# A change to a kernel

A Trainium2 kernel in raw Bass. Each change is traced through the code before it is run; then its result is given, and at the end why.

## The inputs

From the reference program:

~~~python
kernel_name = 'mk_xattn_ffn_d1_seqx_r8_b5b2c8'
~~~

The reference program's inputs, by name, type and shape:

~~~text
x: float32 [8, 128, 512]
ctx_4096: float32 [8, 128, 512]
pos_BxS2: int32 [8, 128]
mask_BxSxS2_ik0: int32 [8, 128, 128]
L0_xattn_Wq: float32 [512, 4096]
L0_xattn_Wk: float32 [512, 1024]
L0_xattn_Wv: float32 [512, 1024]
L0_xattn_Wo: float32 [4096, 512]
L0_ffn_router_weight: float32 [64, 512]
L0_ffn_router_bias: float32 [64]
L0_ffn_expert_bias: float32 [64, 512]
~~~

## The kernel

This version passes the check below. Parts that the changes do not touch are left out, as marked.

~~~python
from contextlib import ExitStack
import numpy as np
import concourse.bass as bass
from concourse import mybir
F32 = mybir.dt.float32
F32R = mybir.dt.float32r
BF16 = mybir.dt.bfloat16
I32 = mybir.dt.int32
ALU = mybir.AluOpType
ACT = mybir.ActivationFunctionType
X_AXIS = mybir.AxisListType.X
B, S, E = 8, 128, 512
KV, GH, D = 8, 4, 128
NX, TOP = 64, 8
MAX_POS, THETA = 512, 10000.0
EPS = 1e-5
SCALE = float(D) ** -0.5
MASKED = -(2.0**100)
P = 128
W = 512
C = E // P
T = B * S
HALF = D // 2
HB = W // S
NH = T // W
KB = KV // GH
STEPS = KV * B
QT = KV * NH * GH
AHEAD = 7
FIRST = 2
U_K = 0
U_V = U_K + KV * NH
U_Q = U_V + KB * B
X_AFTER = 5
KEYS = [(0, 0), (1, 0), (0, 1), (1, 1)] + [(g, half) for g in range(2, KV) for half in range(NH)]
RA, RB = 2, 4
A_Q = KV
B_O = KB * C
FF = 4
WK = 4
def xattn_ffn(nc, x, ctx, pos, mask, rope, wq, wk, wv, wo, router, router_bias, expert_bias, out):
    with ExitStack() as stack:
        kib = 1024
        base = -(-nc.sbuf_base // 32) * 32
        def at(name, cols, dt, offset, parts=P):
            return nc.alloc_sbuf_tensor_at(name, [parts] + cols, dt, offset=base + int(offset * kib))
        def bank(name):
            return stack.enter_context(nc.psum_tensor(name, [P, W], F32))
        def sem(name):
            return stack.enter_context(nc.semaphore(name))
        xT_hi = at("xT_hi", [C, T], F32R, 0)
        xT_lo = at("xT_lo", [C, T], F32R, 16)
        resid = at("resid", [B, E], F32, 32)
# ... lines 54 to 58 left out
        table = at("table", [B, 2 * D], F32, 90)
        mask_in = at("mask_in", [B, S], I32, 98)
        ctx_in = at("ctx_in", [C, T], F32, 74)
        ff_x = at("ff_x", [FF, E], F32, 58)
        ff_xT = at("ff_xT", [E], F32, 66)
        ff_out = at("ff_out", [2, E], F32, 68)
        ff_exp = at("ff_exp", [NX], F32, 72)
        ff_prob = at("ff_prob", [NX], F32, 72.25)
        ff_rest = at("ff_rest", [NX], F32, 72.5)
        ff_kept = at("ff_kept", [NX], F32, 72.75)
        ff_keptT = at("ff_keptT", [S], F32, 73, NX)
        wv_hi = [at("wv0_hi", [C, W], F32R, 122), at("wv1_hi", [C, W], F32R, 138)]
        wv_lo = [at("wv0_lo", [C, W], F32R, 130), at("wv1_lo", [C, W], F32R, 146)]
        wq_hi = at("wq_hi", [GH, C, D], F32R, 122)
# ... lines 73 to 90 left out
        x_norm = at("x_norm", [2, E], F32, 198)
        ident = at("ident", [P], F32, 202)
        routerT = at("routerT", [C, NX], F32, 202.5)
        ebias = at("ebias", [E], F32, 203.5, NX)
        ones = at("ones", [P], F32, 206.75, 1)
        rbias = at("rbias", [NX], F32, 205.5, 1)
        pos_in = at("pos_in", [B], I32, 205.75)
        pos_wrap = at("pos_wrap", [B], F32, 205.8125)
        pos_sum = at("pos_sum", [B], F32, 205.875)
# ... lines 100 to 104 left out
        power = at("power", [B], F32, 206.3125)
# ... lines 106 to 108 left out
        ff_stats = at("ff_stats", [6], F32, 206.4375)
        ff_mv = at("ff_mv", [2], F32, 206.46875)
        ff_var = at("ff_var", [1], F32, 206.5)
        ff_rstd = at("ff_rstd", [1], F32, 206.53125)
        ff_negmax = at("ff_negmax", [1], F32, 206.5625)
        ff_sum = at("ff_sum", [1], F32, 206.59375)
        ff_rsum = at("ff_rsum", [1], F32, 206.625)
        ff_top = at("ff_top", [TOP], F32, 206.65625)
        ff_wsum = at("ff_wsum", [2], F32, 206.6875)
        warm = at("warm", [1], F32, 206.71875)
        assert base + int(207.25 * kib) <= nc.sbuf_usable_end
        proj = [bank("proj0"), bank("proj1")]
        score = [bank("score0"), bank("score1")]
        probT = bank("probT")
        attnT = bank("attnT")
        outp = [bank("outp0"), bank("outp1")]
        key_banks = proj + outp
        table_bank = [score[0], score[1], probT, attnT]
        mixes = [[(proj[1], slice(0, E))]] * (B - 2) + [[(score[1], slice(0, E))],
                                                        [(score[0], slice(0, E // 2)), (probT, slice(E // 2, E))]]
        x_bank = [probT, attnT]
        dma_a = [sem(f"dma_a{i}") for i in range(RA)]
        dma_b = [sem(f"dma_b{i}") for i in range(RB)]
# ... lines 132 to 140 left out
        ones_done = sem("ones_done")
# ... lines 142 to 159 left out
        proj_free = sem("proj_free")
# ... lines 161 to 175 left out
        pt_lo = sem("pt_lo")
# ... lines 177 to 182 left out
        acc_done = sem("acc_done")
        f_stats = sem("f_stats")
        f_mv = sem("f_mv")
        f_var = sem("f_var")
        f_rstd = sem("f_rstd")
        f_x = sem("f_x")
        f_xT = sem("f_xT")
        f_xTs = sem("f_xTs")
        f_logit = sem("f_logit")
        f_max = sem("f_max")
        f_exp = sem("f_exp")
        f_rsum = sem("f_rsum")
        f_prob = sem("f_prob")
        f_top = sem("f_top")
        f_rest = sem("f_rest")
        f_kept = sem("f_kept")
        f_wsum = sem("f_wsum")
        f_keptT = sem("f_keptT")
        f_keptTs = sem("f_keptTs")
        f_mix = sem("f_mix")
        f_scaled = sem("f_scaled")
        f_added = sem("f_added")
        f_out = sem("f_out")
        def projection_bank(u):
            return key_banks[u % len(key_banks)] if u < U_V else proj[u % 2]
        block = stack.enter_context(nc.Block())
        def wait_ring(eng, sems, r, ring):
            r0, g, per = r if isinstance(r, tuple) else (r, 0, 0)
            eng.wait_ge(sems[r0 % ring], 16 * (r0 // ring + 1) + g * (16 * per // ring))
        def heads(tile):
            return tile.rearrange("p (h k) -> p h k", h=GH)
        def chunks(tile):
            return tile.rearrange("p (c k) -> p c k", c=C)
        @block.sync
        def _(sp):
            def load_wo(g, h):
                sp.wait_ge(b_lo, B_O - RB + h + 1 + g * GH)
                sp.dma_start(ring_b[:, h, :], wo[bass.ds(g * (GH * D) + h * D, D), :]).then_inc(dma_b[h % RB], 16)
            def load_wq(g, h):
                sp.wait_ge(a_lo, A_Q - RA + h + 1 + g * GH)
                sp.dma_start(ring_a[:, h % RA, :], wq[bass.ds(g * (GH * P) + h * P, P), :]).then_inc(dma_a[h % RA], 16)
            def load_wv(i):
                half, c = i // C, i % C
                sp.dma_start(ring_b[:, i % RB, :], wv[c * P:(c + 1) * P, half * W:(half + 1) * W]).then_inc(dma_b[i % RB], 16)
            for half in range(NH):
                sp.dma_start(ring_a[:, half, :], wk[half]).then_inc(dma_a[half], 16)
                for c in range(C):
                    cols = slice(half * W, (half + 1) * W)
                    sp.dma_start(ctx_in[:, c, cols], ctx[c * P:(c + 1) * P, cols]).then_inc(dma_ctx[half * C + c], 16)
            for r in range(RA, KV):
                sp.wait_ge(a_lo, r - RA + 1)
                sp.dma_start(ring_a[:, r % RA, :], wk[r]).then_inc(dma_a[r % RA], 16)
                if r == RA + 1:
                    sp.wait_ge(dma_table[B - 1], 16)
                    for half in range(NH):
                        rows = slice(half * HB, (half + 1) * HB)
                        sp.dma_start(resid[:, rows, :], x[rows].rearrange("b s e -> s b e")).then_inc(dma_x[half], 16)
                if r == RA + 2:
                    sp.dma_start(mask_in[:, :, :], mask).then_inc(dma_mask, 16)
                    sp.dma_start(routerT[:, :, :], router).then_inc(dma_router, 16)
                    sp.dma_start(ebias[:, :], expert_bias).then_inc(dma_ffn, 16)
                    sp.dma_start(rbias[:, :], router_bias.unsqueeze(0)).then_inc(dma_ffn, 16)
                if r == RA + 3:
                    for i in range(RB):
                        load_wv(i)
            for i in range(RB, KB * C):
                sp.wait_ge(b_lo, i - RB + 1)
                load_wv(i)
            load_wq(0, 0)
            load_wq(0, 1)
            for h in range(GH):
                load_wo(0, h)
            load_wq(0, 2)
            load_wq(0, 3)
            load_wq(1, 0)
            load_wq(1, 1)
            def stream(g):
                for h in range(GH):
                    load_wo(g + 1, h)
                load_wq(g + 1, 2)
                load_wq(g + 1, 3)
            with sp.Fori(0, KV - 2) as g:
                stream(g)
                load_wq(g + 2, 0)
                load_wq(g + 2, 1)
            stream(KV - 2)
            for b in range(B):
                for i, (_, cols) in enumerate(mixes[b]):
                    sp.wait_ge(f_out, b + i + 1)
                    sp.dma_start(out[b, :, cols], ff_out[:, b % 2, cols]).then_inc(dma_out[b % 2], 16)
            for i, stored in enumerate(dma_out):
                sp.wait_ge(stored, 16 * sum(len(mixes[b]) for b in range(i, B, 2)))
        @block.gpsimd
        def _(pool):
            def rotate(k, half):
                k0, g, per = k
                pool.wait_ge(rot_done, k0 + 1 + g * per)
                pool.tensor_tensor(rot[:, k0 % 2, :], rot[:, k0 % 2, :], sinT[:, half * W:(half + 1) * W],
                                   ALU.mult).then_inc(sin_done, 1)
            def lo_a(dst, hi, slot, count):
                pool.wait_ge(a_hi, count)
                pool.tensor_tensor(dst, chunks(ring_a[:, slot, :]), hi.bitcast(F32), ALU.subtract).then_inc(a_lo, 1)
            def lo_b(dst, hi, slot, count):
                pool.wait_ge(b_hi, count)
                pool.tensor_tensor(dst, ring_b[:, slot, :], hi.bitcast(F32), ALU.subtract).then_inc(b_lo, 1)
            pool.memset(ident[:, :], 0.0).then_inc(ident_done, 1)
            pool.memset(power[:, :], -0.5).then_inc(power_done, 1)
            pool.memset(ones[:, :], 1.0).then_inc(ones_done, 1)
            pool.wait_ge(ident_done, 1)
            pool.affine_select(out=ident[:, :], in_=ident[:, :], compare_op=ALU.not_equal, fill=1.0, base=0,
                               pattern=[[-1, P]], channel_multiplier=1).then_inc(ident_done, 1)
            pool.wait_ge(pos_done, 1)
            for b in range(B):
                pool.indirect_dma_start(table[:, b, :], None, rope,
# ... lines 297 to 315 left out
            def soften(p, count):
                pool.wait_ge(rsum_done, count)
                pool.tensor_tensor(probs[:, p], probs[:, p], rsum[:, p, :].unsqueeze(2).broadcast_to([P, GH, S]),
                                   ALU.mult).then_inc(soft_done, 1)
            def lo_v(g, b, first):
                n = b + g * B
                pool.wait_ge(vhi_done, n + 1)
                if not (first and b < 2):
                    pool.wait_ge(pv_done, n - 1)
                pool.tensor_tensor(v_lo[:, b % 2, :], values[:, b, bass.ds(g * D, D)], v_hi[:, b % 2, :].bitcast(F32),
                                   ALU.subtract).then_inc(vlo_done, 1)
            for j in range(AHEAD):
                rotate((KV * NH + j, 0, 0), j // GH % NH)
# ... lines 329 to 334 left out
            def step(g, b, first=False, last=False):
                n = b + g * B
                if not (first and b < 2):
                    lo_v(g, b, first)
                if not (first and b == 0) and not (last and b + AHEAD - 1 >= B):
                    rotate((KV * NH + AHEAD - 1 + b, g, B), (b + AHEAD - 1) // GH % NH)
                if b < GH and not last:
                    lo_a(wq_lo[:, b], wq_hi[:, b], b % RA, A_Q + GH + b + 1 + g * GH)
                if b == 0 and not first:
                    for h in range(GH):
                        lo_b(wo_lo[:, h, :], wo_hi[:, h, :], h, KB * C + h + 1 + g * GH)
                if last:
                    ffn(b)
                if first and b == 0:
                    lo_v(0, 1, True)
                if not (last and b + FIRST >= B):
                    soften(b % 2, n + FIRST + 1)
            def ffn(b):
                if b >= 3:
                    ffn_add(b - 3)
                if 1 <= b < B + 1:
                    ffn_rstd(b - 1)
            def ffn_rstd(b):
                pool.wait_ge(f_var, b + 1)
                if b >= 1:
                    pool.wait_ge(f_x, b)
                pool.tensor_tensor(ff_rstd[:, :], ff_var[:, :], power[:, 0:1], ALU.pow).then_inc(f_rstd, 1)
            def ffn_add(b):
                pool.wait_ge(f_scaled, b + 1)
                pool.tensor_tensor(resid[:, b, :], ff_x[:, b % FF, :], resid[:, b, :], ALU.add).then_inc(f_added, 1)
            for b in range(B):
                step(0, b, first=True)
            with pool.Fori(1, KV - 1) as g:
# ... lines 368 to 374 left out
        def _(act):
            def swap_halves(u, k):
# ... lines 377 to 381 left out
                act.activation(rot[0:HALF, k0 % 2, :], bank[HALF:P, :], ACT.Copy)
                act.activation(rot[HALF:P, k0 % 2, :], bank[0:HALF, :], ACT.Copy).then_inc(rot_done, 1)
            def hi_a(dst, slot):
                act.activation(dst, chunks(ring_a[:, slot, :]), ACT.Copy).then_inc(a_hi, 1)
            def hi_b(dst, slot):
                act.activation(dst, ring_b[:, slot, :], ACT.Copy).then_inc(b_hi, 1)
            def hi_x(b):
                act.wait_ge(x_ps, b + 1)
                act.activation(xT_hi[:, :, b * S:(b + 1) * S], chunks(x_bank[b % 2][:, :]), ACT.Copy).then_inc(x_hi, 1)
# ... lines 391 to 393 left out
            def copy_table(half):
                for kind, dst in enumerate((cosT, sinT)):
                    i = 2 * half + kind
                    act.wait_ge(table_ps, i + 1)
                    act.activation(dst[:, half * W:(half + 1) * W], table_bank[i][:, :], ACT.Copy).then_inc(table_done, 1)
# ... lines 399 to 435 left out
            def hi_v(g, b, first):
                if not (first and b < 2):
                    act.wait_ge(pv_done, b + g * B - 1)
                act.activation(v_hi[:, b % 2, :], values[:, b, bass.ds(g * D, D)], ACT.Copy).then_inc(vhi_done, 1)
# ... lines 440 to 444 left out
            def hi_wo(g, h):
                wait_ring(act, dma_b, (B_O + h, g, GH), RB)
                hi_b(wo_hi[:, h, :], h)
# ... lines 448 to 457 left out
            def step(g, b, first=False, last=False):
                n = b + g * B
                if not (first and b == 0):
                    if not (last and b + AHEAD - 1 >= B):
                        swap_halves((U_Q + AHEAD - 1 + b, g, B), KV * NH + AHEAD - 1 + b)
                    if not (first and b == 1):
                        hi_v(g, b, first)
                        hi_p(n, False)
                if b < GH and not last:
                    wait_ring(act, dma_a, (A_Q + GH + b, g, GH), RA)
                    act.wait_ge(proj_done, U_Q + GH + b + 1 + g * B)
                    hi_a(wq_hi[:, b], b % RA)
                if b == 0 and not first:
                    for h in range(GH):
                        act.wait_ge(o_done, n * GH - GH + h + 1)
                        hi_wo(g, h)
                if last:
                    ffn(b, 0)
                if not (last and b + FIRST >= B) and not (first and b == 0):
                    exps(b % 2, n + FIRST + 1)
                act.wait_ge(pv_done, n + 1)
                if not (first and b == 0):
                    act.wait_ge(o_done, n * GH)
                act.activation(oT_hi[:, :], attnT[:, :], ACT.Copy).then_inc(ot_hi, 1)
                if first and b == 0:
                    hi_v(0, 1, True)
                    hi_p(1, False)
                    exps(0, FIRST + 1)
                if last:
                    ffn(b, 1)
            def ffn(b, part):
                if part == 0 and b >= 3:
                    ffn_scale(b - 3)
                if part == 0 and b >= 2:
                    ffn_xT(b - 2)
                if part == 0 and b >= 3:
                    ffn_kept(b - 3)
                if part == 1 and b >= 2:
                    ffn_exp(b - 2)
            def ffn_xT(b):
                act.wait_ge(f_xT, b + 1)
                if b >= 1:
                    act.wait_ge(f_logit, b)
                act.activation(ff_xT[:, :], proj[0][:, :], ACT.Copy).then_inc(f_xTs, 1)
            def ffn_scale(b):
                act.wait_ge(f_wsum, b + 1)
                act.activation(ff_x[:, b % FF, :], ff_x[:, b % FF, :], ACT.Copy,
                               scale=ff_wsum[:, b % 2:b % 2 + 1]).then_inc(f_scaled, 1)
            def ffn_exp(b):
                act.wait_ge(f_max, b + 1)
                if b >= 1:
                    act.wait_ge(f_prob, b)
                act.activation(ff_exp[:, :], proj[0][:, 0:NX], ACT.Exp, bias=ff_negmax[:, :],
                               accum_out=ff_sum[:, :]).then_inc(f_exp, 1)
            def ffn_kept(b):
                act.wait_ge(f_keptT, b + 1)
                if b >= 1:
                    act.wait_ge(f_mix, b)
                act.activation(ff_keptT[:, :], mixes[b][0][0][0:NX, 0:S], ACT.Copy).then_inc(f_keptTs, 1)
            for b in range(B):
                step(0, b, first=True)
            with act.Fori(1, KV - 1) as g:
# ... lines 520 to 526 left out
            ffn_kept(B - 2)
            ffn_scale(B - 2)
            ffn_exp(B - 1)
            ffn_scale(B - 1)
            ffn_kept(B - 1)
        @block.vector
        def _(dve):
            def times_cos(u, k, g, per, dst, half):
                dve.wait_ge(rot_done, k + 1 + g * per)
                dve.tensor_tensor(dst, projection_bank(u)[:, :], cosT[:, half * W:(half + 1) * W],
                                  ALU.mult).then_inc(proj_free, 1)
            def add_rotated(u, k, g, per, dst):
                dve.wait_ge(sin_done, k + 1 + g * per)
                dve.wait_ge(proj_free, u + 1 + g * per)
                dve.tensor_tensor(dst, dst, rot[:, k % 2, :], ALU.add).then_inc(rope_done, 1)
            dve.wait_ge(dma_pos, 16)
            dve.tensor_scalar(pos_wrap[:, :], pos_in[:, :], 0.0, float(MAX_POS), ALU.is_lt, ALU.mult).then_inc(pos_wrapped, 1)
            dve.wait_ge(pos_wrapped, 1)
            dve.tensor_tensor(pos_sum[:, :], pos_in[:, :], pos_wrap[:, :], ALU.add).then_inc(pos_summed, 1)
            dve.wait_ge(pos_summed, 1)
            dve.tensor_scalar(pos_idx[:, :], pos_sum[:, :], 0.0, float(MAX_POS - 1), ALU.max, ALU.min).then_inc(pos_done, 1)
            for half in range(NH):
                dve.wait_ge(a_hi, half + 1)
                dve.tensor_tensor(wk_lo[:, half], chunks(ring_a[:, half, :]), wk_hi[:, half].bitcast(F32), ALU.subtract).then_inc(a_lo, 1)
                for c in range(C):
                    cols = slice(half * W, (half + 1) * W)
                    dve.wait_ge(ctx_hi, half * C + c + 1)
                    dve.tensor_tensor(ctxT_lo[:, c, cols], ctx_in[:, c, cols], ctxT_hi[:, c, cols].bitcast(F32),
                                      ALU.subtract).then_inc(ctx_lo, 1)
            for k, (g, half) in enumerate(KEYS):
                dst = kT[:, g, half * W:(half + 1) * W]
# ... lines 558 to 569 left out
            def copy_values(i):
                half, b = i // B, i % B
                dve.wait_ge(proj_done, U_V + i + 1)
                dve.tensor_copy(values[:, b, half * W:(half + 1) * W], proj[i % 2][:, :]).then_inc(proj_free, 1)
# ... lines 574 to 630 left out
            def accumulate(b, count, first):
                dve.wait_ge(o_done, count * GH)
                if not first:
                    dve.wait_ge(acc_done, count - B)
                dve.tensor_tensor(resid[:, b, :], resid[:, b, :], outp[b % 2][:, :], ALU.add).then_inc(acc_done, 1)
# ... lines 636 to 654 left out
            def step(g, b, first=False, last=False):
                n = b + g * B
                ahead = not (last and b + FIRST >= B)
                if ahead:
                    mask_scores(b % 2, (b + FIRST) % B, n + FIRST + 1)
                query = not (last and b + AHEAD - 1 >= B)
                if query:
                    if not (first and b + AHEAD - 1 < 2 * GH):
                        dve.wait_ge(qk_done, ((b + AHEAD - 1) // GH - 1) * GH + g * B)
                    rope_query(b + AHEAD - 1, g, 0)
                if last:
                    ffn(b, 0)
                if not (first and b == 1):
                    lo_p(n)
                if ahead:
                    row_max(b % 2, n + FIRST + 1)
                if query:
                    rope_query(b + AHEAD - 1, g, 1)
                accumulate((b - 1) % B, n, first)
                if last:
                    ffn(b, 1)
                if ahead:
                    invert_sums(b % 2, n + FIRST + 1)
                lo_o(n)
                if last:
                    ffn(b, 2)
            def ffn(b, part):
                if part == 0 and b >= 3:
                    ffn_keep(b - 3)
                if part == 1 and b >= 1:
                    ffn_stats(b - 1)
                if part == 2 and b >= 2:
                    ffn_max(b - 2)
                if part == 2 and b >= 1:
                    ffn_norm(b - 1)
                if part == 2 and b >= 3:
                    ffn_out(b - 3)
            def ffn_stats(b):
                dve.wait_ge(acc_done, B * (KV - 1) + b + 1)
                dve.bn_stats(ff_stats[:, :], resid[:, b, :]).then_inc(f_stats, 1)
                dve.wait_ge(f_stats, b + 1)
                if b >= 1:
                    dve.wait_ge(f_x, b)
                dve.bn_aggr(ff_mv[:, :], ff_stats[:, :]).then_inc(f_mv, 1)
                dve.wait_ge(f_mv, b + 1)
                if b >= 1:
                    dve.wait_ge(f_rstd, b)
                dve.tensor_scalar(ff_var[:, :], ff_mv[:, 1:2], EPS, None, ALU.add).then_inc(f_var, 1)
            def ffn_norm(b):
                dve.wait_ge(f_rstd, b + 1)
                if b >= FF:
                    dve.wait_ge(f_xT, b - FF + 1)
                    dve.wait_ge(f_added, b - FF + 1)
                dve.tensor_scalar(ff_x[:, b % FF, :], resid[:, b, :], ff_mv[:, 0:1], ff_rstd[:, :],
                                  ALU.subtract, ALU.mult).then_inc(f_x, 1)
            def ffn_max(b):
                dve.wait_ge(f_logit, b + 1)
                if b >= 1:
                    dve.wait_ge(f_exp, b)
                dve.tensor_reduce(ff_negmax[:, :], proj[0][:, 0:NX], X_AXIS, ALU.max, negate=True).then_inc(f_max, 1)
            def ffn_keep(b):
                dve.wait_ge(f_exp, b + 1)
                dve.reciprocal(ff_rsum[:, :], ff_sum[:, :]).then_inc(f_rsum, 1)
                dve.wait_ge(f_rsum, b + 1)
                dve.tensor_scalar(ff_prob[:, :], ff_exp[:, :], ff_rsum[:, :], None, ALU.mult).then_inc(f_prob, 1)
                dve.wait_ge(f_prob, b + 1)
                dve.max(ff_top[:, :], ff_prob[:, :]).then_inc(f_top, 1)
                dve.wait_ge(f_top, b + 1)
                dve.match_replace(ff_rest[:, :], ff_top[:, :], ff_prob[:, :], 0.0).then_inc(f_rest, 1)
                if b >= 2:
                    dve.wait_ge(f_scaled, b - 1)
                dve.tensor_reduce(ff_wsum[:, b % 2:b % 2 + 1], ff_top[:, :], X_AXIS, ALU.add).then_inc(f_wsum, 1)
                dve.wait_ge(f_rest, b + 1)
                if b >= 1:
                    dve.wait_ge(f_keptT, b)
                dve.tensor_tensor(ff_kept[:, :], ff_prob[:, :], ff_rest[:, :], ALU.subtract).then_inc(f_kept, 1)
            def ffn_out(b):
                dve.wait_ge(f_added, b + 1)
                if b >= 2:
                    dve.wait_ge(dma_out[b % 2], 16 * (b // 2))
                for i, (bank, cols) in enumerate(mixes[b]):
                    dve.wait_ge(f_mix, b + i + 1)
                    dve.tensor_tensor(ff_out[:, b % 2, cols], resid[:, b, cols], bank[:, cols], ALU.add).then_inc(f_out, 1)
            for b in range(1, B):
                step(0, b, first=True)
            with dve.Fori(1, KV - 1) as g:
# ... lines 741 to 745 left out
            accumulate(B - 1, STEPS, False)
            ffn(B, 1)
            ffn_max(B - 2)
            ffn_norm(B - 1)
            ffn_keep(B - 2)
            ffn_out(B - 3)
            ffn_max(B - 1)
# ... lines 753 to 756 left out
        def _(pe):
# ... lines 758 to 762 left out
            def three(ps, pairs):
                for i, operands in enumerate(pairs):
                    last = pair(ps, operands, i == 0, i == len(pairs) - 1)
                return last
# ... lines 767 to 811 left out
            def project_query(b0, g):
                h, half = b0 % GH, b0 // GH % NH
                if half == 0:
                    pe.wait_ge(a_lo, A_Q + b0 // B * GH + h + 1 + g * GH)
                pe.wait_ge(proj_free, U_Q + b0 - 1 + g * B)
                cols = slice(half * W, (half + 1) * W)
                three(proj[b0 % 2][:, :], [(wq_hi[:, h, c, :], wq_lo[:, h, c, :],
                                            xT_hi[:, c, cols], xT_lo[:, c, cols]) for c in range(C)]).then_inc(proj_done, 1)
# ... lines 820 to 829 left out
            def step(g, b, first=False, last=False):
                n = b + g * B
                if not (last and b + FIRST >= B):
                    scores(b + FIRST, g)
                pe.wait_ge(soft_done, n + 1)
                if not (first and b == 0):
                    pe.wait_ge(pt_lo, n)
                for h in range(GH):
                    ins = pe.transpose(probT[:, h * S:(h + 1) * S], probs[:, b % 2, h, :], ident[:, :])
                ins.then_inc(pt_done, 1)
                if not (first and b == 0):
                    output((b - 1) % B, n - 1, first and b < 3, b == 1, g, (lambda: ffn(b, 0)) if last else None)
                if first and b == 0:
                    project_query(AHEAD, 0)
                pe.wait_ge(pt_lo, n + 1)
                pe.wait_ge(vlo_done, n + 1)
                if not (first and b == 0):
                    pe.wait_ge(ot_lo, n)
                three(attnT[:, :], [(v_hi[:, b % 2, :], v_lo[:, b % 2, :], pT_hi[:, :], pT_lo[:, :])]).then_inc(pv_done, 1)
                if not (last and b + AHEAD >= B) and not (first and b == 0):
                    project_query(b + AHEAD, g)
                if last:
                    ffn(b, 1)
            def output(b, n, first, fresh, g, before_last=None):
                pe.wait_ge(ot_lo, n + 1)
                if not first:
                    pe.wait_ge(acc_done, n - 1)
                for h in range(GH):
                    if fresh:
                        pe.wait_ge(b_lo, KB * C + h + 1 + g * GH)
                    cols = slice(h * S, (h + 1) * S)
                    w = (wo_hi[:, h, :], wo_lo[:, h, :])
                    if before_last and h == GH - 1:
                        before_last()
                    pe.matmul(outp[b % 2][:, :], oT_hi[:, cols], w[0], start=h == 0, stop=False)
                    pe.matmul(outp[b % 2][:, :], oT_hi[:, cols], w[1], start=False, stop=False)
                    pe.matmul(outp[b % 2][:, :], oT_lo[:, cols], w[0], start=False, stop=h == GH - 1).then_inc(o_done, 1)
            def ffn(b, part):
                if part == 0 and b >= 2:
                    ffn_xT(b - 2)
                if part == 0 and b >= 3:
                    ffn_kept(b - 3)
                if part == 1 and b >= 2:
                    ffn_logits(b - 2)
                if part == 1 and b >= 3:
                    ffn_mix(b - 3)
            def ffn_xT(b):
                pe.wait_ge(f_x, b + 1)
                if b == 0:
                    pe.wait_ge(proj_free, U_Q + QT - 1)
                else:
                    pe.wait_ge(f_exp, b)
                for c in range(C):
                    last = pe.transpose(proj[0][:, c * P:(c + 1) * P], ff_x[:, b % FF, c * P:(c + 1) * P], ident[:, :])
                last.then_inc(f_xT, 1)
            def ffn_logits(b):
                pe.wait_ge(f_xTs, b + 1)
                if b == 0:
                    pe.wait_ge(dma_router, 16)
                    pe.wait_ge(ones_done, 1)
                    pe.wait_ge(dma_ffn, 32)
                for c in range(C):
                    pe.matmul(proj[0][:, 0:NX], ff_xT[:, c * P:(c + 1) * P], routerT[:, c, :], start=c == 0, stop=False)
                pe.matmul(proj[0][:, 0:NX], ones[:, :], rbias[:, :], start=False, stop=True).then_inc(f_logit, 1)
            def ffn_kept(b):
                pe.wait_ge(f_kept, b + 1)
                if b == 0:
                    pe.wait_ge(proj_free, U_Q + QT)
                elif b < B - 2:
                    pe.wait_ge(f_out, b)
                else:
                    pe.wait_ge(exp_done, STEPS)
                    pe.wait_ge(pt_lo, STEPS)
                pe.transpose(mixes[b][0][0][0:NX, 0:S], ff_kept[:, :], ident[:, :]).then_inc(f_keptT, 1)
            def ffn_mix(b):
                pe.wait_ge(f_keptTs, b + 1)
                for bank, cols in mixes[b]:
                    pe.matmul(bank[:, cols], ff_keptT[:, :], ebias[:, cols], start=True, stop=True).then_inc(f_mix, 1)
            for j in range(AHEAD):
                if j % GH == 0:
                    pe.wait_ge(x_lo, (j // GH + 1) * HB)
# ... lines 911 to 930 left out
def rope_table():
    inv = (np.float32(1.0) / np.float32(THETA) ** (np.arange(0, D, 2, dtype=np.float32) / np.float32(D))).astype(np.float32)
    angle = np.arange(MAX_POS, dtype=np.float32)[:, None] * inv[None, :]
    cos, sin = np.cos(angle), np.sin(angle)
    return np.concatenate([cos, cos, -sin, sin], axis=1).astype(np.float32)
def kernel(x, ctx_4096, pos_BxS2, mask_BxSxS2_ik0, L0_xattn_Wq, L0_xattn_Wk, L0_xattn_Wv, L0_xattn_Wo,
# ... lines 937 to 939 left out
    def tiled(w, n):
        return w.reshape(C, P, n, D).transpose(2, 1, 0, 3).reshape(n, P, C * D)
# ... lines 942 to 957 left out
    ins = [nc.dram_tensor(k, a.shape, mybir.dt.from_np(a.dtype), kind="ExternalInput").ap() for k, a in arrays.items()]
    out = nc.dram_tensor("out", (B, S, E), F32, kind="ExternalOutput").ap()
# ... lines 960 to 962 left out
~~~

## The check

Each version is built for the chip and then run in the instruction-level simulator with its race detector on. The run must end, and the outputs must be finite and agree with the reference within bounds. A version can fail by a data race, a semaphore race, a deadlock, NaN or inf, wrong values, a read of memory that it has not written, or a refusal by the build. The simulator fills memory that was never written with NaN and refuses most reads of bytes that still belong to an earlier tile.

## Change 1, to the kernel above

~~~diff
--- before.py
+++ after.py
@@ -36,7 +36,7 @@
 RA, RB = 2, 4
 A_Q = KV
 B_O = KB * C
-FF = 4
+FF = 2
 WK = 4
 def xattn_ffn(nc, x, ctx, pos, mask, rope, wq, wk, wv, wo, router, router_bias, expert_bias, out):
     with ExitStack() as stack:
@@ -59,14 +59,19 @@
         table = at("table", [B, 2 * D], F32, 90)
         mask_in = at("mask_in", [B, S], I32, 98)
         ctx_in = at("ctx_in", [C, T], F32, 74)
-        ff_x = at("ff_x", [FF, E], F32, 58)
+        ff_y = at("ff_y", [FF, E], F32, 58)
+        ff_eb_hi = at("ff_eb_hi", [E], F32R, 62)
+        ff_eb_lo = at("ff_eb_lo", [E], F32R, 64)
         ff_xT = at("ff_xT", [E], F32, 66)
         ff_out = at("ff_out", [2, E], F32, 68)
-        ff_exp = at("ff_exp", [NX], F32, 72)
-        ff_prob = at("ff_prob", [NX], F32, 72.25)
-        ff_rest = at("ff_rest", [NX], F32, 72.5)
-        ff_kept = at("ff_kept", [NX], F32, 72.75)
-        ff_keptT = at("ff_keptT", [S], F32, 73, NX)
+        ff_logit = at("ff_logit", [NX], F32, 72)
+        ff_exp = at("ff_exp", [FF, NX], F32, 72.25)
+        ff_rest = at("ff_rest", [FF, NX], F32, 72.75)
+        ff_kept = at("ff_kept", [NX], F32, 73.25)
+        ff_split = at("ff_split", [2, NX], F32R, 73.5)
+        ff_splitT = at("ff_splitT", [S], F32R, 74)
+        ff_colsum = at("ff_colsum", [NX], F32, 74.5)
+        ff_shift = at("ff_shift", [2, NX], F32, 74.75)
         wv_hi = [at("wv0_hi", [C, W], F32R, 122), at("wv1_hi", [C, W], F32R, 138)]
         wv_lo = [at("wv0_lo", [C, W], F32R, 130), at("wv1_lo", [C, W], F32R, 146)]
         wq_hi = at("wq_hi", [GH, C, D], F32R, 122)
@@ -91,9 +96,9 @@
         x_norm = at("x_norm", [2, E], F32, 198)
         ident = at("ident", [P], F32, 202)
         routerT = at("routerT", [C, NX], F32, 202.5)
-        ebias = at("ebias", [E], F32, 203.5, NX)
-        ones = at("ones", [P], F32, 206.75, 1)
-        rbias = at("rbias", [NX], F32, 205.5, 1)
+        ebias = at("ebias", [E], F32, 203.5)
+        ones = at("ones", [P], F32, 206.75)
+        rbias = at("rbias", [NX], F32, 205.5)
         pos_in = at("pos_in", [B], I32, 205.75)
         pos_wrap = at("pos_wrap", [B], F32, 205.8125)
         pos_sum = at("pos_sum", [B], F32, 205.875)
@@ -109,12 +114,16 @@
         ff_stats = at("ff_stats", [6], F32, 206.4375)
         ff_mv = at("ff_mv", [2], F32, 206.46875)
         ff_var = at("ff_var", [1], F32, 206.5)
-        ff_rstd = at("ff_rstd", [1], F32, 206.53125)
-        ff_negmax = at("ff_negmax", [1], F32, 206.5625)
-        ff_sum = at("ff_sum", [1], F32, 206.59375)
-        ff_rsum = at("ff_rsum", [1], F32, 206.625)
+        ff_rstd = at("ff_rstd", [2], F32, 206.53125)
+        ff_mr = at("ff_mr", [2], F32, 206.5625)
+        ff_negmax = at("ff_negmax", [1], F32, 206.59375)
+        ff_sum = at("ff_sum", [FF], F32, 206.625)
         ff_top = at("ff_top", [TOP], F32, 206.65625)
-        ff_wsum = at("ff_wsum", [2], F32, 206.6875)
+        ff_kept_sum = at("ff_kept_sum", [1], F32, 206.6875)
+        ff_rsum = at("ff_rsum", [FF], F32, 75.25)
+        ff_weight = at("ff_weight", [1], F32, 75.28125)
+        ff_scale = at("ff_scale", [2], F32, 75.3125)
+        ff_bias = at("ff_bias", [2], F32, 75.34375)
         warm = at("warm", [1], F32, 206.71875)
         assert base + int(207.25 * kib) <= nc.sbuf_usable_end
         proj = [bank("proj0"), bank("proj1")]
@@ -124,8 +133,7 @@
         outp = [bank("outp0"), bank("outp1")]
         key_banks = proj + outp
         table_bank = [score[0], score[1], probT, attnT]
-        mixes = [[(proj[1], slice(0, E))]] * (B - 2) + [[(score[1], slice(0, E))],
-                                                        [(score[0], slice(0, E // 2)), (probT, slice(E // 2, E))]]
+        mixes = [proj[1]] * (B - 2) + [score[1], score[0]]
         x_bank = [probT, attnT]
         dma_a = [sem(f"dma_a{i}") for i in range(RA)]
         dma_b = [sem(f"dma_b{i}") for i in range(RB)]
@@ -185,23 +193,32 @@
         f_mv = sem("f_mv")
         f_var = sem("f_var")
         f_rstd = sem("f_rstd")
-        f_x = sem("f_x")
+        f_mr = sem("f_mr")
+        f_shift = sem("f_shift")
+        f_colsum = sem("f_colsum")
+        f_colsums = sem("f_colsums")
+        f_ebhi = sem("f_ebhi")
+        f_eblo = sem("f_eblo")
         f_xT = sem("f_xT")
         f_xTs = sem("f_xTs")
+        f_raw = sem("f_raw")
         f_logit = sem("f_logit")
         f_max = sem("f_max")
         f_exp = sem("f_exp")
         f_rsum = sem("f_rsum")
-        f_prob = sem("f_prob")
         f_top = sem("f_top")
         f_rest = sem("f_rest")
         f_kept = sem("f_kept")
-        f_wsum = sem("f_wsum")
+        f_khi = sem("f_khi")
+        f_klo = sem("f_klo")
+        f_ksum = sem("f_ksum")
+        f_weight = sem("f_weight")
+        f_scale = sem("f_scale")
+        f_bias = sem("f_bias")
+        f_y = sem("f_y")
         f_keptT = sem("f_keptT")
         f_keptTs = sem("f_keptTs")
         f_mix = sem("f_mix")
-        f_scaled = sem("f_scaled")
-        f_added = sem("f_added")
         f_out = sem("f_out")
         def projection_bank(u):
             return key_banks[u % len(key_banks)] if u < U_V else proj[u % 2]
@@ -240,8 +257,9 @@
                 if r == RA + 2:
                     sp.dma_start(mask_in[:, :, :], mask).then_inc(dma_mask, 16)
                     sp.dma_start(routerT[:, :, :], router).then_inc(dma_router, 16)
-                    sp.dma_start(ebias[:, :], expert_bias).then_inc(dma_ffn, 16)
-                    sp.dma_start(rbias[:, :], router_bias.unsqueeze(0)).then_inc(dma_ffn, 16)
+                    sp.dma_start(ebias[0:NX, :], expert_bias).then_inc(dma_ffn, 16)
+                    sp.dma_start(ebias[NX:2 * NX, :], expert_bias).then_inc(dma_ffn, 16)
+                    sp.dma_start(rbias[:, :], router_bias.unsqueeze(0).broadcast_to([P, NX])).then_inc(dma_ffn, 16)
                 if r == RA + 3:
                     for i in range(RB):
                         load_wv(i)
@@ -267,11 +285,10 @@
                 load_wq(g + 2, 1)
             stream(KV - 2)
             for b in range(B):
-                for i, (_, cols) in enumerate(mixes[b]):
-                    sp.wait_ge(f_out, b + i + 1)
-                    sp.dma_start(out[b, :, cols], ff_out[:, b % 2, cols]).then_inc(dma_out[b % 2], 16)
+                sp.wait_ge(f_out, b + 1)
+                sp.dma_start(out[b], ff_out[:, b % 2, :]).then_inc(dma_out[b % 2], 16)
             for i, stored in enumerate(dma_out):
-                sp.wait_ge(stored, 16 * sum(len(mixes[b]) for b in range(i, B, 2)))
+                sp.wait_ge(stored, 16 * len(range(i, B, 2)))
         @block.gpsimd
         def _(pool):
             def rotate(k, half):
@@ -343,6 +360,9 @@
                 if b == 0 and not first:
                     for h in range(GH):
                         lo_b(wo_lo[:, h, :], wo_hi[:, h, :], h, KB * C + h + 1 + g * GH)
+                if last and b == 0:
+                    pool.wait_ge(f_ebhi, 1)
+                    pool.tensor_tensor(ff_eb_lo[:, :], ebias[:, :], ff_eb_hi[:, :].bitcast(F32), ALU.subtract).then_inc(f_eblo, 1)
                 if last:
                     ffn(b)
                 if first and b == 0:
@@ -351,17 +371,31 @@
                     soften(b % 2, n + FIRST + 1)
             def ffn(b):
                 if b >= 3:
-                    ffn_add(b - 3)
+                    ffn_weight(b - 3)
                 if 1 <= b < B + 1:
                     ffn_rstd(b - 1)
             def ffn_rstd(b):
                 pool.wait_ge(f_var, b + 1)
+                if b >= 2:
+                    pool.wait_ge(f_bias, b - 1)
+                pool.tensor_tensor(ff_rstd[:, b % 2:b % 2 + 1], ff_var[:, :], power[:, 0:1], ALU.pow).then_inc(f_rstd, 1)
+                pool.wait_ge(f_rstd, b + 1)
+                pool.tensor_tensor(ff_mr[:, b % 2:b % 2 + 1], ff_mv[:, 0:1], ff_rstd[:, b % 2:b % 2 + 1], ALU.mult).then_inc(f_mr, 1)
+            def ffn_weight(b):
+                pool.wait_ge(f_ksum, b + 1)
+                pool.wait_ge(f_rsum, b + 1)
                 if b >= 1:
-                    pool.wait_ge(f_x, b)
-                pool.tensor_tensor(ff_rstd[:, :], ff_var[:, :], power[:, 0:1], ALU.pow).then_inc(f_rstd, 1)
-            def ffn_add(b):
-                pool.wait_ge(f_scaled, b + 1)
-                pool.tensor_tensor(resid[:, b, :], ff_x[:, b % FF, :], resid[:, b, :], ALU.add).then_inc(f_added, 1)
+                    pool.wait_ge(f_bias, b)
+                pool.tensor_tensor(ff_weight[:, :], ff_kept_sum[:, :], ff_rsum[:, b % FF:b % FF + 1], ALU.mult).then_inc(f_weight, 1)
+                pool.wait_ge(f_weight, b + 1)
+                pool.wait_ge(f_rstd, b + 1)
+                pool.wait_ge(f_mr, b + 1)
+                if b >= 2:
+                    pool.wait_ge(f_y, b - 1)
+                pool.tensor_scalar(ff_scale[:, b % 2:b % 2 + 1], ff_weight[:, :], ff_rstd[:, b % 2:b % 2 + 1], 1.0,
+                                   ALU.mult, ALU.add).then_inc(f_scale, 1)
+                pool.tensor_scalar(ff_bias[:, b % 2:b % 2 + 1], ff_weight[:, :], ff_mr[:, b % 2:b % 2 + 1], -1.0,
+                                   ALU.mult, ALU.mult).then_inc(f_bias, 1)
             for b in range(B):
                 step(0, b, first=True)
             with pool.Fori(1, KV - 1) as g:
@@ -471,6 +505,11 @@
                     for h in range(GH):
                         act.wait_ge(o_done, n * GH - GH + h + 1)
                         hi_wo(g, h)
+                if last and b == 0:
+                    act.wait_ge(dma_ffn, 48)
+                    act.activation(ff_eb_hi[:, :], ebias[:, :], ACT.Copy).then_inc(f_ebhi, 1)
+                    act.wait_ge(f_colsum, 1)
+                    act.activation(ff_colsum[:, :], proj[1][:, 0:NX], ACT.Copy, scale=-1.0).then_inc(f_colsums, 1)
                 if last:
                     ffn(b, 0)
                 if not (last and b + FIRST >= B) and not (first and b == 0):
@@ -487,33 +526,37 @@
                     ffn(b, 1)
             def ffn(b, part):
                 if part == 0 and b >= 3:
-                    ffn_scale(b - 3)
+                    ffn_kept(b - 3)
                 if part == 0 and b >= 2:
                     ffn_xT(b - 2)
                 if part == 0 and b >= 3:
-                    ffn_kept(b - 3)
+                    ffn_scale(b - 3)
                 if part == 1 and b >= 2:
                     ffn_exp(b - 2)
             def ffn_xT(b):
                 act.wait_ge(f_xT, b + 1)
                 if b >= 1:
-                    act.wait_ge(f_logit, b)
+                    act.wait_ge(f_raw, b)
                 act.activation(ff_xT[:, :], proj[0][:, :], ACT.Copy).then_inc(f_xTs, 1)
             def ffn_scale(b):
-                act.wait_ge(f_wsum, b + 1)
-                act.activation(ff_x[:, b % FF, :], ff_x[:, b % FF, :], ACT.Copy,
-                               scale=ff_wsum[:, b % 2:b % 2 + 1]).then_inc(f_scaled, 1)
+                act.wait_ge(f_scale, b + 1)
+                act.wait_ge(f_bias, b + 1)
+                if b >= FF:
+                    act.wait_ge(f_out, b - FF + 1)
+                act.activation(ff_y[:, b % FF, :], resid[:, b, :], ACT.Identity,
+                               bias=ff_bias[:, b % 2:b % 2 + 1], scale=ff_scale[:, b % 2:b % 2 + 1]).then_inc(f_y, 1)
             def ffn_exp(b):
                 act.wait_ge(f_max, b + 1)
-                if b >= 1:
-                    act.wait_ge(f_prob, b)
-                act.activation(ff_exp[:, :], proj[0][:, 0:NX], ACT.Exp, bias=ff_negmax[:, :],
-                               accum_out=ff_sum[:, :]).then_inc(f_exp, 1)
+                if b >= FF:
+                    act.wait_ge(f_kept, b - FF + 1)
+                    act.wait_ge(f_rsum, b - FF + 1)
+                act.activation(ff_exp[:, b % FF, :], ff_logit[:, :], ACT.Exp, bias=ff_negmax[:, :],
+                               accum_out=ff_sum[:, b % FF:b % FF + 1]).then_inc(f_exp, 1)
             def ffn_kept(b):
                 act.wait_ge(f_keptT, b + 1)
                 if b >= 1:
                     act.wait_ge(f_mix, b)
-                act.activation(ff_keptT[:, :], mixes[b][0][0][0:NX, 0:S], ACT.Copy).then_inc(f_keptTs, 1)
+                act.activation(ff_splitT[:, :], mixes[b][:, 0:S], ACT.Copy).then_inc(f_keptTs, 1)
             for b in range(B):
                 step(0, b, first=True)
             with act.Fori(1, KV - 1) as g:
@@ -527,8 +570,8 @@
             ffn_kept(B - 2)
             ffn_scale(B - 2)
             ffn_exp(B - 1)
+            ffn_kept(B - 1)
             ffn_scale(B - 1)
-            ffn_kept(B - 1)
         @block.vector
         def _(dve):
             def times_cos(u, k, g, per, dst, half):
@@ -685,8 +728,6 @@
                     ffn_stats(b - 1)
                 if part == 2 and b >= 2:
                     ffn_max(b - 2)
-                if part == 2 and b >= 1:
-                    ffn_norm(b - 1)
                 if part == 2 and b >= 3:
                     ffn_out(b - 3)
             def ffn_stats(b):
@@ -694,47 +735,55 @@
                 dve.bn_stats(ff_stats[:, :], resid[:, b, :]).then_inc(f_stats, 1)
                 dve.wait_ge(f_stats, b + 1)
                 if b >= 1:
-                    dve.wait_ge(f_x, b)
+                    dve.wait_ge(f_mr, b)
                 dve.bn_aggr(ff_mv[:, :], ff_stats[:, :]).then_inc(f_mv, 1)
                 dve.wait_ge(f_mv, b + 1)
                 if b >= 1:
                     dve.wait_ge(f_rstd, b)
                 dve.tensor_scalar(ff_var[:, :], ff_mv[:, 1:2], EPS, None, ALU.add).then_inc(f_var, 1)
-            def ffn_norm(b):
+            def ffn_max(b):
+                dve.wait_ge(f_mr, b + 1)
+                if b == 0:
+                    dve.wait_ge(f_colsums, 1)
+                    dve.wait_ge(dma_ffn, 48)
+                dve.scalar_tensor_tensor(ff_shift[:, b % 2, :], ff_colsum[:, :], ff_mr[:, b % 2:b % 2 + 1], rbias[:, :],
+                                         ALU.mult, ALU.add).then_inc(f_shift, 1)
+                dve.wait_ge(f_shift, b + 1)
                 dve.wait_ge(f_rstd, b + 1)
-                if b >= FF:
-                    dve.wait_ge(f_xT, b - FF + 1)
-                    dve.wait_ge(f_added, b - FF + 1)
-                dve.tensor_scalar(ff_x[:, b % FF, :], resid[:, b, :], ff_mv[:, 0:1], ff_rstd[:, :],
-                                  ALU.subtract, ALU.mult).then_inc(f_x, 1)
-            def ffn_max(b):
-                dve.wait_ge(f_logit, b + 1)
+                dve.wait_ge(f_raw, b + 1)
                 if b >= 1:
                     dve.wait_ge(f_exp, b)
-                dve.tensor_reduce(ff_negmax[:, :], proj[0][:, 0:NX], X_AXIS, ALU.max, negate=True).then_inc(f_max, 1)
+                dve.scalar_tensor_tensor(ff_logit[:, :], proj[0][:, 0:NX], ff_rstd[:, b % 2:b % 2 + 1], ff_shift[:, b % 2, :],
+                                         ALU.mult, ALU.add).then_inc(f_logit, 1)
+                dve.wait_ge(f_logit, b + 1)
+                dve.tensor_reduce(ff_negmax[:, :], ff_logit[:, :], X_AXIS, ALU.max, negate=True).then_inc(f_max, 1)
             def ffn_keep(b):
+                exp, rest = ff_exp[:, b % FF, :], ff_rest[:, b % FF, :]
                 dve.wait_ge(f_exp, b + 1)
-                dve.reciprocal(ff_rsum[:, :], ff_sum[:, :]).then_inc(f_rsum, 1)
-                dve.wait_ge(f_rsum, b + 1)
-                dve.tensor_scalar(ff_prob[:, :], ff_exp[:, :], ff_rsum[:, :], None, ALU.mult).then_inc(f_prob, 1)
-                dve.wait_ge(f_prob, b + 1)
-                dve.max(ff_top[:, :], ff_prob[:, :]).then_inc(f_top, 1)
+                dve.max(ff_top[:, :], exp).then_inc(f_top, 1)
                 dve.wait_ge(f_top, b + 1)
-                dve.match_replace(ff_rest[:, :], ff_top[:, :], ff_prob[:, :], 0.0).then_inc(f_rest, 1)
+                dve.match_replace(rest, ff_top[:, :], exp, 0.0).then_inc(f_rest, 1)
                 if b >= 2:
-                    dve.wait_ge(f_scaled, b - 1)
-                dve.tensor_reduce(ff_wsum[:, b % 2:b % 2 + 1], ff_top[:, :], X_AXIS, ALU.add).then_inc(f_wsum, 1)
+                    dve.wait_ge(f_out, b - 1)
+                dve.reciprocal(ff_rsum[:, b % FF:b % FF + 1], ff_sum[:, b % FF:b % FF + 1]).then_inc(f_rsum, 1)
                 dve.wait_ge(f_rest, b + 1)
+                dve.tensor_tensor(ff_kept[:, :], exp, rest, ALU.subtract).then_inc(f_kept, 1)
+                if b >= 1:
+                    dve.wait_ge(f_weight, b)
+                dve.tensor_reduce(ff_kept_sum[:, :], ff_top[:, :], X_AXIS, ALU.add).then_inc(f_ksum, 1)
+                dve.wait_ge(f_kept, b + 1)
                 if b >= 1:
                     dve.wait_ge(f_keptT, b)
-                dve.tensor_tensor(ff_kept[:, :], ff_prob[:, :], ff_rest[:, :], ALU.subtract).then_inc(f_kept, 1)
+                dve.tensor_copy(ff_split[:, 0, :], ff_kept[:, :]).then_inc(f_khi, 1)
+                dve.wait_ge(f_khi, b + 1)
+                dve.tensor_tensor(ff_split[:, 1, :], ff_kept[:, :], ff_split[:, 0, :].bitcast(F32), ALU.subtract).then_inc(f_klo, 1)
             def ffn_out(b):
-                dve.wait_ge(f_added, b + 1)
+                dve.wait_ge(f_y, b + 1)
                 if b >= 2:
                     dve.wait_ge(dma_out[b % 2], 16 * (b // 2))
-                for i, (bank, cols) in enumerate(mixes[b]):
-                    dve.wait_ge(f_mix, b + i + 1)
-                    dve.tensor_tensor(ff_out[:, b % 2, cols], resid[:, b, cols], bank[:, cols], ALU.add).then_inc(f_out, 1)
+                dve.wait_ge(f_mix, b + 1)
+                dve.scalar_tensor_tensor(ff_out[:, b % 2, :], mixes[b][:, :], ff_rsum[:, b % FF:b % FF + 1], ff_y[:, b % FF, :],
+                                         ALU.mult, ALU.add).then_inc(f_out, 1)
             for b in range(1, B):
                 step(0, b, first=True)
             with dve.Fori(1, KV - 1) as g:
@@ -746,7 +795,6 @@
             accumulate(B - 1, STEPS, False)
             ffn(B, 1)
             ffn_max(B - 2)
-            ffn_norm(B - 1)
             ffn_keep(B - 2)
             ffn_out(B - 3)
             ffn_max(B - 1)
@@ -848,6 +896,8 @@
                 three(attnT[:, :], [(v_hi[:, b % 2, :], v_lo[:, b % 2, :], pT_hi[:, :], pT_lo[:, :])]).then_inc(pv_done, 1)
                 if not (last and b + AHEAD >= B) and not (first and b == 0):
                     project_query(b + AHEAD, g)
+                if last and b + AHEAD == B:
+                    ffn_colsum()
                 if last:
                     ffn(b, 1)
             def output(b, n, first, fresh, g, before_last=None):
@@ -873,38 +923,43 @@
                     ffn_logits(b - 2)
                 if part == 1 and b >= 3:
                     ffn_mix(b - 3)
+            def ffn_colsum():
+                pe.wait_ge(dma_router, 16)
+                pe.wait_ge(ones_done, 1)
+                pe.wait_ge(proj_free, U_Q + QT)
+                for c in range(C):
+                    last = pe.matmul(proj[1][:, 0:NX], ones[:, :], routerT[:, c, :], start=c == 0, stop=c == C - 1)
+                last.then_inc(f_colsum, 1)
             def ffn_xT(b):
-                pe.wait_ge(f_x, b + 1)
+                pe.wait_ge(acc_done, B * (KV - 1) + b + 1)
                 if b == 0:
                     pe.wait_ge(proj_free, U_Q + QT - 1)
                 else:
-                    pe.wait_ge(f_exp, b)
+                    pe.wait_ge(f_logit, b)
                 for c in range(C):
-                    last = pe.transpose(proj[0][:, c * P:(c + 1) * P], ff_x[:, b % FF, c * P:(c + 1) * P], ident[:, :])
+                    last = pe.transpose(proj[0][:, c * P:(c + 1) * P], resid[:, b, c * P:(c + 1) * P], ident[:, :])
                 last.then_inc(f_xT, 1)
             def ffn_logits(b):
                 pe.wait_ge(f_xTs, b + 1)
+                for c in range(C):
+                    last = pe.matmul(proj[0][:, 0:NX], ff_xT[:, c * P:(c + 1) * P], routerT[:, c, :], start=c == 0, stop=c == C - 1)
+                last.then_inc(f_raw, 1)
+            def ffn_kept(b):
+                pe.wait_ge(f_klo, b + 1)
                 if b == 0:
-                    pe.wait_ge(dma_router, 16)
-                    pe.wait_ge(ones_done, 1)
-                    pe.wait_ge(dma_ffn, 32)
-                for c in range(C):
-                    pe.matmul(proj[0][:, 0:NX], ff_xT[:, c * P:(c + 1) * P], routerT[:, c, :], start=c == 0, stop=False)
-                pe.matmul(proj[0][:, 0:NX], ones[:, :], rbias[:, :], start=False, stop=True).then_inc(f_logit, 1)
-            def ffn_kept(b):
-                pe.wait_ge(f_kept, b + 1)
-                if b == 0:
-                    pe.wait_ge(proj_free, U_Q + QT)
+                    pe.wait_ge(f_colsums, 1)
                 elif b < B - 2:
                     pe.wait_ge(f_out, b)
                 else:
                     pe.wait_ge(exp_done, STEPS)
-                    pe.wait_ge(pt_lo, STEPS)
-                pe.transpose(mixes[b][0][0][0:NX, 0:S], ff_kept[:, :], ident[:, :]).then_inc(f_keptT, 1)
+                pe.transpose(mixes[b][:, 0:S], ff_split[:, :, :].rearrange("p a k -> p (a k)").bitcast(F32), ident[:, :]).then_inc(f_keptT, 1)
             def ffn_mix(b):
                 pe.wait_ge(f_keptTs, b + 1)
-                for bank, cols in mixes[b]:
-                    pe.matmul(bank[:, cols], ff_keptT[:, :], ebias[:, cols], start=True, stop=True).then_inc(f_mix, 1)
+                if b == 0:
+                    pe.wait_ge(f_ebhi, 1)
+                    pe.wait_ge(f_eblo, 1)
+                pe.matmul(mixes[b][:, :], ff_splitT[:, :], ff_eb_hi[:, :], start=True, stop=False)
+                pe.matmul(mixes[b][:, :], ff_splitT[:, :], ff_eb_lo[:, :], start=False, stop=True).then_inc(f_mix, 1)
             for j in range(AHEAD):
                 if j % GH == 0:
                     pe.wait_ge(x_lo, (j // GH + 1) * HB)
~~~

### Trace

1. Diff in order.
- FF goes 4 to 2. ff_x is replaced by ff_y at 58; ff_eb_hi/lo, ff_logit, ff_split, ff_splitT, ff_colsum and ff_shift are added up to 75.25, with small columns to 75.35.
- ebias, ones and rbias now cover 128 partitions. ff_rstd, ff_mr, ff_sum and ff_rsum get two columns.
- `mixes` becomes one bank per b: proj[1] six times, then score[1], score[0].
- Semaphores: f_x, f_prob, f_wsum, f_scaled and f_added go; f_mr, f_shift, f_colsum, f_colsums, f_ebhi, f_eblo, f_raw, f_khi, f_klo, f_ksum, f_weight, f_scale, f_bias and f_y come.
- sync: ebias loaded twice, rbias broadcast, one store per b.
- gpsimd: ff_eb_lo at last b == 0, ffn_rstd extended, ffn_weight new.
- scalar: at last b == 0, ff_eb_hi and a copy of proj[1] into ff_colsum; ffn order changed.
- vector: ffn_norm removed; ffn_max, ffn_keep, ffn_out rewritten.
- tensor: ffn_colsum after project_query; ffn_xT reads resid; logits, kept and mix rewritten.

2. Space. ff_y takes 2*512*4 = 4 KiB, 58 to 62; the two bias tensors end at 66; ff_xT 68; ff_out 72; ff_logit 72.25; ff_exp 72.75; ff_rest 73.25; ff_kept 73.5; ff_split 74; ff_splitT 74.5; ff_colsum 74.75; ff_shift 75.25. None of these overlap each other. From 74 up they lie on ctx_in, whose printed readers are in the key/value phase. Whether an omitted tensor also lies there cannot be told from the printed lines. ones is 512 bytes, 206.75 to 207.25, within the assert. The small columns are 32 bytes apart, and ff_top fills exactly 32.

3. Algebra. Logits become rstd*(x@W) + (-colsum*mr + rbias), with `scale=-1.0` giving the minus sign. y is resid*(w*rstd+1) - w*mr, and the output adds mix*rsum. This equals the old formula. The split stacks hi on partitions 0..63 and lo on 64..127 after the transpose; ebias rows are duplicated to match, so K = 128 sums both. Values agree on paper.

4. Loads. dma_ffn now gets three increments of 16, and the readers wait 48, the full count. The Trainium skill's DMA page says only the full count means the data landed. This closes.

5. The new waits on the scalar engine. In step, under `if last and b == 0:` stand `act.wait_ge(f_ebhi...)`-free code for ff_eb_hi, then `act.wait_ge(f_colsum, 1)`. Who increments f_colsum? Only `last.then_inc(f_colsum, 1)` in ffn_colsum, called on the tensor engine by `if last and b + AHEAD == B:`. With AHEAD = 7 and B = 8 that is b = 1, after that step's output and attnT matmuls. So the scalar engine in last step 0 waits for the tensor engine's last step 1. Can the tensor engine get there without anything later from the scalar engine?

6. Run by hand, g = 7, n = 56 + b. In tensor step b = 1, n = 57: `output((b - 1) % B, n - 1, ...)` begins with `pe.wait_ge(ot_lo, n + 1)`, its n being 56, so ot_lo >= 57. ot_lo's producer, lo_o, is omitted; by its name it consumes oT_hi, but that is not needed for the argument because of the next gate.

7. ffn_colsum itself: `pe.wait_ge(proj_free, U_Q + QT)`. U_V = 16, U_Q = 16 + 2*8 = 32, QT = 8*2*4 = 64, so 96. proj_free rises once per projection: 16 keys, 16 values, 64 queries. The value 96 therefore needs the last query, index 63. times_cos performs that increment only after `dve.wait_ge(rot_done, k + 1 + g * per)`.

8. rot_done is raised by swap_halves on the scalar engine. Its call is `swap_halves((U_Q + AHEAD - 1 + b, g, B), ...)`, guarded by `not (last and b + AHEAD - 1 >= B)`. With g = 7: b = 0 gives query 6 + 56 = 62, and b = 1 gives 7 + 56 = 63. So query 63 is swapped in scalar step last b = 1, which lies after the blocked wait in step last b = 0. Could an earlier swap supply it? The vector engine's rope_query(b + AHEAD - 1) has the same index, and project_query(b + AHEAD) issues query 63 in tensor step last b = 0, so its swap cannot be earlier than that; the only printed call that covers it is b = 1. The heads of swap_halves and rope_query are omitted, but the printed rot_done increment and the call indices fix the order.

9. The cycle: scalar (last, b = 0) waits f_colsum; f_colsum needs tensor ffn_colsum; that waits proj_free 96; that waits vector times_cos of query 63; that waits rot_done from scalar (last, b = 1). The Trainium skill's PSUM page makes the scalar queue strict FIFO, so the later swap cannot pass the wait. A second path also blocks: the oT_hi copy of n = 56, `act.activation(oT_hi[:, :], attnT[:, :], ACT.Copy).then_inc(ot_hi, 1)`, is behind the same wait.

10. Would something stop the run earlier? All new ffn work sits at `last`. Before that only the loads and full-width memset differ. The rbias source is a zero-step read with 128 destination partitions; a source may repeat, as the Trainium skill's DMA page notes. The memset of ones goes to its own bytes.

11. Operand legality. GpSimd's new operands are all SBUF. `scalar_tensor_tensor` reads one PSUM tensor, proj[0] or mixes[b], plus SBUF ones, within the one-PSUM-input rule. The mix matmuls pair F32R with F32R, the others F32 with F32. Outputs are 64 or 512 fp32 columns, at most one bank. Nothing to refuse shows here.

12. Remaining hazards, briefly. ff_exp's slot reuse waits f_kept and f_rsum of b - 2; f_kept follows f_rest, so max and match_replace are done. ff_rsum's reuse waits f_out b - 1, two batches back. ff_mr's slot is rewritten after f_bias b - 1. proj[0] is overwritten by the transpose after f_logit b. mixes[6] and mixes[7] use the score banks after exp_done. These close.

13. Weighing: the cycle of steps 5 to 9 is met on every schedule at the first step of the last group, before the new FFN stages run. No fault certain to come earlier was found. The forecast is a hang.

Verdict before the run: it deadlocks (chance of passing: 3 in 100).

### Result

The version deadlocked.

~~~text
DeadlockException: Deadlock detected!
simulate(): machine quiescent with 7 timeline(s) still parked — deadlock:
  Core 0: DVE waits for ACT, ACT waits for PE, PE waits for DVE.
  The program has branches, so an instruction said to be still to come may never run.
  Core 0: DVE is stuck at I-2439 (EventSemaphore, just before kernel.py:664): exp_done (Sem161) is 58 and must be >= 59. ACT I-1537 (Activation, kernel.py:467) would add 1, but comes 5 instructions after I-1531, where ACT is stuck; 5 more instructions would add to it.
  Core 0: ACT is stuck at I-1531 (Activation, kernel.py:512): f_colsum (Sem180) is 0 and must be >= 1. PE I-4377 (Matmult, kernel.py:931) would add 1, but comes 21 instructions after I-4349, where PE is stuck.
  Core 0: PE is stuck at I-4349 (EventSemaphore, just before kernel.py:914): ot_lo (Sem171) is 56 and must be >= 57. DVE I-2443 (TensorTensor, kernel.py:688) would add 1, but comes 3 instructions after I-2439, where DVE is stuck; 7 more instructions would add to it.
  Core 0: PL is stuck at I-700 (TensorTensor, kernel.py:335): rsum_done (Sem162) is 58 and must be >= 59. DVE I-2440 (Reciprocal, kernel.py:664) would add 1, but comes 1 instruction after I-2439, where DVE is stuck; 5 more instructions would add to it.
  Core 0: SP is stuck at I-289 (DMACopy, kernel.py:289): f_out (Sem204) is 0 and must be >= 1. DVE I-2556 (TensorScalarPtr, kernel.py:785) would add 1, but comes 72 instructions after I-2439, where DVE is stuck; 7 more instructions would add to it.
~~~

## Trying a fix

Steps 5 to 9 found this: ACT I-1531 holds f_colsum at 0, needing 1, and withholds exp_done 59 from DVE, which parks PE at ot_lo 56. The copy into `ff_colsum` must follow the scalar's last step 1; last step 2, before `ffn(b, 0)`, still precedes its readers.

~~~diff
--- before.py
+++ after.py
@@ -509,4 +509,5 @@
                     act.wait_ge(dma_ffn, 48)
                     act.activation(ff_eb_hi[:, :], ebias[:, :], ACT.Copy).then_inc(f_ebhi, 1)
+                if last and b == 2:
                     act.wait_ge(f_colsum, 1)
                     act.activation(ff_colsum[:, :], proj[1][:, 0:NX], ACT.Copy, scale=-1.0).then_inc(f_colsums, 1)
~~~

Scalar last step 1 now swaps query 63 and waits for pv_done 58; the tensor engine then needs only proj_free 96 for f_colsum. The first readers of f_colsums are vector ffn_max(0), late in last step 2, and tensor ffn_kept(0), in last step 3, so no new cycle forms. The bias tensors stay at last step 0. The remaining risk is a second fault in the FFN stages that never ran: a left-out overlap above 74 KiB or the left-out tail order. Chance of passing: 81 in 100.

The patched version passed the check.

The run confirms the move in the simulator; the patched version was not run on a chip. The patch cures the fault and keeps the whole change; only the copy into `ff_colsum` comes later. Four phrases of the try are loose. Steps 5 to 9 found the wait, but the link through `exp_done` comes from the message. ACT I-1531 does not itself hold f_colsum at 0: it waits, and PE does not reach the matmul that would raise it. "must follow the scalar's last step 1" is too strong: a place inside that step, after `swap_halves`, `hi_v` and `hi_p`, would likely do. "needs only proj_free 96" omits `dma_router` and `ones_done`, both raised earlier.

## Why change 1 failed

The rule is that an in-order engine may wait only for a signal whose sender needs nothing that the engine issues after the wait. Before the change no scalar instruction read a column sum, and `exps(b % 2, n + FIRST + 1)` of last step 0 stood behind no wait on tensor step 1.

A chip would hang too (not run): the PSUM page of the Trainium skill makes the ScalarE queue strict FIFO, and its page on hangs names unsatisfiable semaphore waits as a cause.

The trace in hindsight. The forecast was right. Step 5 decided it: a scalar wait at last b = 0 on a signal sent by tensor step b = 1. The slips are small and do not touch the forecast. Step 8 says that the heads of swap_halves and rope_query are omitted, but rope_query is left out whole. Step 11 gives 64 or 512 output columns and passes over the transposes, which write 128, still within one bank; and the scalar_tensor_tensor that writes ff_shift reads no PSUM. The route in steps 7 to 9, through proj_free 96 and query 63, also closes a cycle, but the run stopped sooner, at the ot_lo gate that step 6 set aside as "not needed". The reported link runs through the exps call in the same scalar step, which the trace did not name; step 9's blocked oT_hi copy is a neighbouring path. Step 6 names the left-out lo_o without resting on it. The patched version keeps all the other changed lines, so the space, legality and slot-reuse doubts of steps 2, 11 and 12 are settled for the simulator.

To carry over. When a one-off wait is added to an in-order engine's pipelined step, find where the other engine sends the signal and check that nothing it must do up to and including that send needs, directly or through other engines, anything the waiting engine issues after the wait.
